# A change to a kernel

A Trainium2 kernel in raw Bass. Each change is traced through the code before it is run; then its result is given, and at the end why.

## The inputs

The reference program's inputs, by name, type and shape:

~~~text
L0_attn_u: float32 [2, 4096, 512]
L0_attn_in_proj_w: float32 [2320, 512]
L0_attn_conv_w: float32 [1280, 4]
L0_attn_conv_b: float32 [1280]
L0_attn_dt_bias: float32 [16]
L0_attn_A_log: float32 [16]
L0_attn_D: float32 [16]
L0_attn_norm_w: float32 [1024]
L0_attn_out_proj_w: float32 [512, 1024]
L0_ffn_fast_b: float32 [16, 16]
L0_ffn_w_fc: float32 [2048, 512]
L0_ffn_w_proj: float32 [512, 2048]
L0_ffn_u: float32 [2048, 16]
L0_ffn_v: float32 [16, 512]
L0_ffn_gate: float32 []
~~~

## The kernel

This version passes the check below. Parts that the changes do not touch are left out, as marked.

~~~python
from contextlib import ExitStack
import concourse.bass as bass
from concourse import mybir
P = 128
F32 = mybir.dt.float32
F32R = mybir.dt.float32r
ALU = mybir.AluOpType
ACT = mybir.ActivationFunctionType
BATCH = 2
SEQ = 4096
DM = 512
KD = DM // P
HEADS = 16
HD = 64
DI = HEADS * HD
NST = 128
TAPS = 4
HIST = TAPS - 1
MX = (DI + 2 * NST) // P
PAIRS = MX // 2
# ... lines 21 to 23 left out
RANK = 16
TOK = 256
CH = TOK // P
# ... lines 27 to 30 left out
NQ = HEADS // QUAD
W_ZX = 2 * DI + 2 * NST
W_ALL = W_ZX + HEADS
Z0, X0, DT0 = 0, DI, W_ZX
G2 = DI // 512
# ... lines 36 to 38 left out
        self.sem, self.per_unit = sem, per_unit
class Unit:
    def __init__(self, it, b):
        self.it, self.b = it, b
        self.n = it * 2 + b
    def back(self, k):
        return Unit(self.it - k // 2, self.b) if k % 2 == 0 else Unit(
            self.it - (k - self.b + 1) // 2, 1 - self.b)
    def ahead(self, k):
        return Unit(self.it + (self.b + k) // 2, (self.b + k) % 2)
    def exists(self):
        return not isinstance(self.n, int) or 0 <= self.n < UNITS
def wait(eng, signal, unit, k):
    value = unit.n * signal.per_unit + k
    if isinstance(value, int) and value <= 0:
        return
    eng.wait_ge(signal.sem, value)
# ... lines 56 to 63 left out
def mm3(pe, out, parts_l, parts_r, first=True, last=True):
    n = len(parts_l[0])
    combos = [(0, 0), (0, 1), (1, 0)]
    ins = None
    for k in range(n):
        for j, (a, b) in enumerate(combos):
            ins = pe.matmul(out, parts_l[a][k], parts_r[b][k],
                            start=first and k == 0 and j == 0, stop=last and k == n - 1 and j == 2)
    return ins
def inverse_root(pool, out, mean_square, eps_t, power_t, unit, added, ready):
    pool.tensor_tensor(out, mean_square, eps_t, ALU.add).then_inc(added.sem, 1)
    wait(pool, added, unit, 1)
    pool.tensor_tensor(out, out, power_t, ALU.pow).then_inc(ready.sem, 1)
def phase1(nc, x, w_in, conv_w, conv_b, dt_bias, a_log, d_skip, ident_d, tri_d, yg):
    with ExitStack() as ctx:
        def sb(name, shape, dt=F32):
            return ctx.enter_context(nc.sbuf_tensor(name, shape, dt))
# ... lines 81 to 84 left out
        def sig(name, per_unit):
            return Signal(sem(name), per_unit)
        w_hi = sb("w_hi", [P, KD, W_ALL], F32R)
        w_lo = sb("w_lo", [P, KD, W_ALL], F32R)
        x_in = sb("x_in", [P, 2, CH, DM])
# ... lines 90 to 92 left out
        raw = sb("raw", [P, 2, MX, TOK + HIST])
        acc = sb("acc", [P, MX, TOK])
        bcT = sb("bcT", [P, 2, 2, TOK])
# ... lines 96 to 105 left out
        ident = sb("ident", [P, P])
        tri = sb("tri", [P, P])
        ones = sb("ones", [P, P])
        sel = sb("sel", [48, HEADS], F32R)
        acsT = sb("acsT", [48, 2, TOK], F32R)
        st = sb("st", [P, 2, CH, 6])
        mv = sb("mv", [P, 2, CH, 2])
        rstd = sb("rstd", [P, 2, CH])
        eps_t = sb("eps_t", [P, CH])
        pace = sb("pace", [P, 1])
        power_t = sb("power_t", [P, CH])
        v = sb("v", [P, 2, CH, HEADS])
        nabs = sb("nabs", [P, 2, CH, HEADS])
        ex = sb("ex", [P, 2, CH, HEADS])
        ln1p = sb("ln1p", [P, 2, CH, HEADS])
        dt = sb("dt", [P, 2, CH, HEADS])
        a = sb("a", [P, 2, CH, HEADS])
# ... lines 123 to 129 stand in the diff
        ps_t = ps("ps_t")
        ps_x = [ps(f"ps_x{i}") for i in range(2)]
        ps_b = [ps(f"ps_b{i}") for i in range(2)]
# ... lines 133 to 135 left out
        c_load = sem("c_load")
        w_hi_done = sem("w_hi_done")
        w_lo_done = sem("w_lo_done")
        setup = sem("setup")
# ... lines 140 to 143 left out
        with nc.Block() as block:
            @block.sync
            def _(sp):
                for k in range(KD):
                    if k >= 2:
                        sp.wait_ge(w_lo_done, k - 1)
                    sp.dma_start(stage(k), w_in[k * P:(k + 1) * P, :]).then_inc(w_load[k % 2], 16)
# ... lines 151 to 157 stand in the diff
                             allow_slow_non_contiguous=True).then_inc(c_load, 16)
            @block.scalar
            def _(act):
# ... lines 161 to 163 left out
                act.wait_ge(c_load, 16 * 7)
                act.activation(neg_a[:, 0, :], neg_a[:, 0, :], ACT.Exp).then_inc(setup_act, 1)
            @block.vector
            def _(dve):
                dve.memset(state[:, :, :], 0.0).then_inc(setup, 1)
                dve.memset(raw[:, :, :, 0:HIST], 0.0).then_inc(setup, 1)
                dve.memset(ones[:, :], 1.0).then_inc(setup, 1)
                dve.memset(acsT[:, :, :].bitcast(F32), 0.0).then_inc(setup, 1)
                dve.memset(sel[:, :].bitcast(F32), 0.0).then_inc(setup, 1)
                dve.memset(eps_t[:, :], LN_EPS).then_inc(setup, 1)
                dve.memset(power_t[:, :], -0.5).then_inc(setup, 1)
                dve.wait_ge(setup, 7)
                for k in range(KD):
                    dve.wait_ge(w_hi_done, k + 1)
                    dve.tensor_tensor(w_lo[:, k, :], stage(k), w_hi[:, k, :].bitcast(F32),
                                      ALU.subtract).then_inc(w_lo_done, 1)
                dve.wait_ge(c_load, 16 * 7)
                dve.tensor_copy(sel[0:HEADS, :], ident[0:HEADS, 0:HEADS]).then_inc(setup, 1)
                dve.tensor_copy(sel[32:32 + HEADS, :], ident[32:32 + HEADS, 32:32 + HEADS]).then_inc(setup, 1)
                dve.wait_ge(setup_act, 1)
                dve.tensor_scalar(neg_a[:, 0, :], neg_a[:, 0, :], -1.0, None, ALU.mult).then_inc(setup, 1)
        x_loaded = [sig(f"x_loaded{b}", 8) for b in range(2)]
        ln_step = sig("ln_step", 4)
        rstd_eps = sig("rstd_eps", 1)
        rstd_ready = sig("rstd_ready", 1)
        xn_ready = sig("xn_ready", 2)
        xnT_ps = sig("xnT_ps", 2)
# ... lines 191 to 196 stand in the diff
        dt_ln = sig("dt_ln", 1)
        dt_ready = sig("dt_ready", 1)
        a_ready = sig("a_ready", 1)
        cum_ps = sig("cum_ps", 1)
        cum_step = sig("cum_step", 4)
        cum_ready = sig("cum_ready", 1)
# ... lines 203 to 209 stand in the diff
        x_tok_ready = sig("x_tok_ready", PAIRS)
        z_ps = sig("z_ps", CH * G2)
        zs_ready = sig("zs_ready", CH * G2)
# ... lines 213 to 215 left out
        seg_ready = sig("seg_ready", CH * NQ)
        e_ready = sig("e_ready", CH * NQ)
        s_ready = sig("s_ready", CH * NQ)
        off_ps = sig("off_ps", CH * G2)
        y_off = sig("y_off", CH * G2)
        st_ps = sig("st_ps", CH * G2)
        st_decayed = sig("st_decayed", CH)
        st_added = sig("st_added", CH * G2)
        intra_ps = sig("intra_ps", CH * NQ)
        y_intra = sig("y_intra", CH * G2)
        xdt_ready = sig("xdt_ready", CH)
        xdd_ready = sig("xdd_ready", CH)
        xd_ready = sig("xd_ready", CH)
        y_skip = sig("y_skip", CH)
        y_ready = sig("y_ready", CH)
# ... lines 231 to 240 stand in the diff
            @block.sync
            def _(sp):
                def load(u):
                    if u.exists():
                        wait(sp, xn_ready, u.back(2), CH)
                        sp.dma_start(x_in[:, u.b, :, :], x_v[u.b, u.it]).then_inc(x_loaded[u.b].sem, 16)
                def step(u):
                    load(u.ahead(2))
                    for c in range(CH):
                        wait(sp, y_ready, u, c + 1)
                        sp.dma_start(yg_v[u.b, u.it, c], y[:, c, :]).then_inc(y_stored[c].sem, 16)
                for n in range(2):
                    load(Unit(0, 0).ahead(n))
                over_units(sp, step)
                for c in range(CH):
                    sp.wait_ge(y_stored[c].sem, 16 * UNITS)
            @block.gpsimd
            def _(pool):
                def ln_root(u):
                    if u.exists():
                        wait(pool, ln_step, u, 4)
                        wait(pool, xn_ready, u.back(2), CH)
                        inverse_root(pool, rstd[:, u.b, :], mv[:, u.b, :, 1], eps_t[:, :],
# ... lines 264 to 269 stand in the diff
                        pool.tensor_tensor(
                            xd[:, :].rearrange("p (h d) -> p h d", d=HD),
# ... lines 272 to 278 stand in the diff
            @block.tensor
            def _(pe):
                def x_free(u, use):
                    j = X_ORDER.index(use) - 2
                    w = u if j >= 0 else u.back(1)
                    kind, i = X_ORDER[j % NX]
                    wait(pe, X_FREED[kind], w, i + 1)
                def transpose_xn(u):
                    if not u.exists():
                        return
# ... lines 289 to 295 stand in the diff
                            ins = pe.transpose(ps_t[:, k * P:(k + 1) * P], xn[:, c, k * P:(k + 1) * P],
                                               ident[:, :])
                        ins.then_inc(xnT_ps.sem, 1)
                def xn_parts(c0, n):
                    return [[t[:, k, c0:c0 + n] for k in range(KD)] for t in (xnT_hi, xnT_lo)]
                def w_parts(c0, n):
                    return [[t[:, k, c0:c0 + n] for k in range(KD)] for t in (w_hi, w_lo)]
# ... lines 303 to 312 stand in the diff
                    for m in (2 * i, 2 * i + 1):
                        ins = mm3(pe, bank[:, (m % 2) * TOK:(m % 2 + 1) * TOK],
                                  w_parts(X0 + m * P, P), xn_parts(0, TOK))
                    ins.then_inc(x_ps.sem, 1)
                def cumulate(u):
                    x_free(u, ("cum", 0))
                    wait(pe, a_ready, u, 1)
                    bank = x_bank(u, ("cum", 0))
                    a_u = a[:, u.b, :, :].rearrange("p c h -> p (c h)")
                    pe.matmul(bank[:, 0:CH * HEADS], tri[:, :], a_u, start=True, stop=True)
                    pe.matmul(bank[:, 32:32 + CH * HEADS], ones[:, :], a_u, start=True, stop=True)
                    for c in range(CH):
                        ins = pe.matmul(bank[0:HEADS, (c + 1) * P:(c + 2) * P], a[:, u.b, c, :], tri[:, :],
                                        start=True, stop=True)
                    ins.then_inc(cum_ps.sem, 1)
                def project_z(u, i):
                    x_free(u, ("z", i))
                    c, g = divmod(i, G2)
# ... lines 331 to 350 stand in the diff
                    return ps_y[(c * 5 + i) % 2]
                def c_dot_b(u, c):
                    if c == 0:
                        wait(pe, xc_ready, u, PAIRS)
                    wait(pe, st_added, u, G2 * c - 1)
                    s = slice(c * P, (c + 1) * P)
# ... lines 357 to 365 stand in the diff
                                        acsT[:, u.b, c * P:(c + 1) * P], start=True, stop=True)
                    ins.then_inc(bc_ps.sem, 1)
                def off_diagonal(u, c, g):
                    wait(pe, st_added, u.back(1 + 1), 2 * G2) if c == 0 else None
                    wait(pe, st_added, u, G2 * c)
                    if g == 1:
                        wait(pe, cbm_ready, u, c + 1)
                    pe.matmul(y_bank(c, 1 + g)[:, :], bcT[:, u.b, 1, c * P:(c + 1) * P],
                              state[:, u.b, g * 512:(g + 1) * 512], start=True, stop=True
                              ).then_inc(off_ps.sem, 1)
                def new_state(u, c, g):
                    wait(pe, y_off, u, G2 * c + g + 1)
                    wait(pe, xdd_ready, u, c + 1)
                    if c == 0 and g == 0:
                        wait(pe, x_tok_ready, u, PAIRS)
                    pe.matmul(y_bank(c, 3 + g)[:, :], b_tok[:, u.b, c, :], xdd[:, g * 512:(g + 1) * 512],
                              start=True, stop=True).then_inc(st_ps.sem, 1)
                def intra(u, c, q):
                    if q % 2 == 0:
                        wait(pe, y_intra, u, G2 * c + q // 2)
# ... lines 386 to 390 left out
                        o = (hh % 8) * HD
                        ins = pe.matmul(ps_i[:, o:o + HD], e_buf[:, q % 2, h, :],
                                        xdt[:, hh * HD:(hh + 1) * HD], start=True, stop=True)
# ... lines 394 to 401 stand in the diff
                    intra(u, c, 0)
                    broadcast(u, c, 2)
                    intra(u, c, 1)
                    new_state(u, c, 0)
                    broadcast(u, c, 3)
# ... lines 407 to 410 left out
                def step(u):
                    n = u.ahead(1)
# ... lines 413 to 448 stand in the diff
            def _(act):
                def xn_high(u):
                    if not u.exists():
# ... lines 452 to 458 stand in the diff
                def softplus(u):
                    wait(act, dt_nabs, u, 1)
                    act.activation(ex[:, u.b], nabs[:, u.b], ACT.Exp).then_inc(dt_ex.sem, 1)
                    wait(act, dt_ex, u, 1)
                    act.activation(ln1p[:, u.b], ex[:, u.b], ACT.Ln, bias=1.0).then_inc(dt_ln.sem, 1)
                def exp_cum(u):
                    wait(act, cum_ready, u, 1)
                    act.activation(ecum[:, u.b], cum[:, u.b], ACT.Exp).then_inc(ecum_ready.sem, 1)
                def raw_copy(u, i):
                    wait(act, x_ps, u, i + 1)
                    wait(act, hist_done, u.back(2), 1)
# ... lines 470 to 477 stand in the diff
                def x_tok_copy(u, i):
# ... lines 479 to 489 stand in the diff
                    wait(act, z_ps, u, i + 1)
                    wait(act, y_ready, u.back(2), CH)
# ... lines 492 to 497 stand in the diff
                        ins = act.activation(e_buf[:, q % 2, h, :], ps_b[q % 2][:, h * P:(h + 1) * P],
                                             ACT.Relu, bias=cum[:, u.b, 0, c, q * QUAD + h:q * QUAD + h + 1],
                                             scale=-1.0)
                    ins.then_inc(seg_ready.sem, 1)
                    wait(act, seg_ready, u, c * NQ + q + 1)
                    act.activation(e_buf[:, q % 2], e_buf[:, q % 2], ACT.Exp, scale=-1.0
                                   ).then_inc(e_ready.sem, 1)
# ... lines 505 to 550 stand in the diff
                def heads(t):
# ... lines 552 to 568 stand in the diff
                        dve.tensor_scalar(xn[:, c, :], x_in[:, b, c, :], mv[:, b, c, 0:1],
                                          rstd[:, b, c:c + 1], ALU.subtract, ALU.mult
                                          ).then_inc(xn_ready.sem, 1)
                def xn_low(u):
                    if not u.exists():
                        return
                    for c in range(CH):
                        wait(dve, hi_ready, u, c + 1)
                        dve.tensor_tensor(xnT_lo[:, :, c * P:(c + 1) * P],
# ... lines 578 to 589 stand in the diff
                def dt_second(u):
                    b = u.b
                    wait(dve, dt_ln, u, 1)
                    dve.scalar_tensor_tensor(dt[:, b], v[:, b], 0.0, ln1p[:, b], ALU.max, ALU.add
                                             ).then_inc(dt_ready.sem, 1)
                    wait(dve, dt_ready, u, 1)
                    dve.tensor_tensor(a[:, b], dt[:, b], neg_a[:, :, :].to_broadcast([P, CH, HEADS]),
                                      ALU.mult).then_inc(a_ready.sem, 1)
                def cum_copy(u):
                    b = u.b
                    bank = x_bank(u, ("cum", 0))
                    acs = bank[:, 0:CH * HEADS].rearrange("p (c h) -> p c h", c=CH)
                    tot = bank[:, 32:32 + CH * HEADS].rearrange("p (c h) -> p c h", c=CH)
                    accT = bank[0:HEADS, P:P + TOK]
                    wait(dve, cum_ps, u, 1)
                    dve.tensor_copy(cum[:, b, 0], acs).then_inc(cum_step.sem, 1)
                    dve.tensor_copy(acsT[0:HEADS, b, :], accT).then_inc(cum_step.sem, 1)
                    dve.tensor_copy(cum[:, b, 2], tot).then_inc(cum_step.sem, 1)
                    wait(dve, cum_step, u, 1)
                    dve.tensor_tensor(cum[:, b, 1], tot, cum[:, b, 0], ALU.subtract
                                      ).then_inc(cum_step.sem, 1)
                    wait(dve, cum_step, u, 2)
                    dve.tensor_tensor(acsT[32:32 + HEADS, b, :], accT, acsT[0:HEADS, b, :].bitcast(F32),
# ... lines 613 to 639 stand in the diff
                    b = u.b
                    wait(dve, cb_ps, u, c + 1)
                    wait(dve, intra_ps, u, c * NQ)
                    wait(dve, st_ps, u, G2 * c)
                    dve.tensor_tensor(cbm[:, c, :], ps_y[(c * 5) % 2][:, 0:P], tri[:, :], ALU.mult
                                      ).then_inc(cbm_ready.sem, 1)
                    if c == 0:
                        wait(dve, x_tok_ready, u, PAIRS)
                        wait(dve, ecum_ready, u, 1)
                    dve.tensor_tensor(heads(xdt[:, :]), heads(x_tok[:, b, c, :]), per_head(dt[:, b, c, :]),
                                      ALU.mult).then_inc(xdt_ready.sem, 1)
                    wait(dve, xdt_ready, u, c + 1)
                    dve.tensor_tensor(heads(xdd[:, :]), heads(xdt[:, :]), per_head(ecum[:, b, 1, c, :]),
                                      ALU.mult).then_inc(xdd_ready.sem, 1)
# ... lines 654 to 660 left out
                def from_state(u, c, g):
                    wait(dve, off_ps, u, G2 * c + g + 1)
# ... lines 663 to 669 left out
                def decay_state(u, c):
                    wait(dve, off_ps, u, G2 * c + 2)
                    wait(dve, st_added, u, G2 * c)
# ... lines 673 to 675 left out
                def add_state(u, c, g):
                    wait(dve, st_ps, u, G2 * c + g + 1)
# ... lines 678 to 681 left out
                def add_intra(u, c, g):
                    wait(dve, intra_ps, u, c * NQ + 2 * g + 2)
                    wait(dve, y_off, u, G2 * c + g + 1)
                    s = y[:, c, g * 512:(g + 1) * 512]
                    dve.tensor_tensor(s, ps_i[:, :], s, ALU.add).then_inc(y_intra.sem, 1)
                def finish(u, c):
                    wait(dve, xd_ready, u, c + 1)
                    wait(dve, y_intra, u, G2 * c + 2)
                    dve.tensor_tensor(y[:, c, :], y[:, c, :], xd[:, :], ALU.add).then_inc(y_skip.sem, 1)
                    wait(dve, y_skip, u, c + 1)
                    if c == 0:
                        wait(dve, zs_ready, u, CH * G2)
                    dve.tensor_tensor(y[:, c, :], y[:, c, :], zs[:, u.b, c, :], ALU.mult
# ... lines 695 to 710 left out
                    add_intra(u, c, 1)
                    finish(u, c)
# ... lines 713 to 755 stand in the diff
def phase2(nc, x, yg, norm_w, w_out, w_fc, w_proj, u_t, v_lr, fast_bt, gate, ident_d, out):
    with ExitStack() as ctx:
        def sb(name, shape, dt=F32):
            return ctx.enter_context(nc.sbuf_tensor(name, shape, dt))
        def sem(name):
            return ctx.enter_context(nc.semaphore(name))
        def sig(name, per_unit):
            return Signal(sem(name), per_unit)
# ... lines 764 to 772 left out
        yT_hi = sb("yT_hi", [P, MI, TOK], F32R)
# ... lines 774 to 784 left out
        ident = sb("ident2", [P, P])
# ... lines 786 to 790 left out
        st = sb("st2", [P, 2, CH, 6])
        mv = sb("mv2", [P, 2, CH, 2])
# ... lines 793 to 797 left out
        pace = sb("pace2", [P, 1])
        power_t = sb("power2_t", [P, CH])
        rms = sb("rms", [P, 2, CH])
        banks = [ctx.enter_context(nc.psum_tensor(f"q{i}", [P, 512], F32)) for i in range(8)]
        ps_t, ps_u, ps_o, ps_d = banks[0:2], banks[2:4], banks[4:6], banks[6:8]
# ... lines 803 to 832 left out
        with nc.Block() as block:
            @block.sync
            def _(sp):
                sp.dma_start(ident[:, :], ident_d).then_inc(const_in, 16)
                sp.dma_start(gate_b[:, :], gate.partition_broadcast(P)).then_inc(const_in, 16)
                sp.dma_start(vr[:, :], v_lr).then_inc(const_in, 16)
                sp.dma_start(fbt[:, :], fast_bt).then_inc(const_in, 16)
                sp.dma_start(nw[:, :], norm_w.rearrange("(m p) -> p m", p=P),
                             allow_slow_non_contiguous=True).then_inc(const_in, 16)
                for h in range(2):
                    sp.dma_start(u_half[h], u_t[:, h * 1024:(h + 1) * 1024]).then_inc(lr_in, 16)
                for n in range(16):
                    if n >= 2:
                        before = n - 2
                        done = before // 8 * 4 + before % 4 + 1
                        sp.wait_ge(abs_done if before // 4 % 2 == 0 else tern_done, done)
                    if n < 8:
                        sp.dma_start(piece(n), fc_v[n % 4]).then_inc(piece_in[n % 2], 16)
# ... lines 851 to 853 left out
                sp.wait_ge(tern_done, 8)
                sp.dma_start(wo_raw, wo_v).then_inc(wo_in, 16)
# ... lines 856 to 901 left out
            def _(dve):
# ... lines 903 to 907 left out
                def ternary(i, w, src, thresholds):
                    loads = 4 * (i // 4) + 2 + i % 4 // 2 + 1
                    dve.wait_ge(piece_in[i % 2], 16 * loads)
                    dve.tensor_tensor(w, src, thresholds, ALU.is_gt).then_inc(tern_step, 1)
# ... lines 912 to 914 left out
                    dve.tensor_tensor(w, w.bitcast(F32), src, ALU.subtract).then_inc(tern_done, 1)
# ... lines 916 to 922 left out
                for j in range(4):
                    dve.tensor_scalar(half[:, j * 512:(j + 1) * 512], banks[j][:, :], 0.5 / DM, 0.5e-5,
                                      ALU.mult, ALU.max).then_inc(half_done, 1)
# ... lines 926 to 928 left out
                for j in range(4):
                    dve.wait_ge(col_ps, j + 1)
                    dve.tensor_scalar(sfc[:, 4 * j:4 * j + 4],
                                      banks[4 + j][:, :].rearrange("p (i t) -> p i t", i=4)[:, :, 0],
                                      2.0, None, ALU.mult).then_inc(col_read, 1)
# ... lines 934 to 936 left out
                for h in range(2):
# ... lines 938 to 941 left out
                    dve.scalar_tensor_tensor(u_half[h], u_half[h], gate_b[0:RANK, 0:1], rec,
                                             ALU.mult, ALU.mult).then_inc(lr_step, 1)
                    dve.wait_ge(lr_step, n + 2)
                    dve.tensor_scalar(u_half[h], u_half[h], 0.5, None, ALU.mult).then_inc(lr_step, 1)
# ... lines 946 to 959 left out
                dve.tensor_scalar(so[:, :], so[:, :], 2.0, None, ALU.mult).then_inc(half_done, 1)
# ... lines 961 to 977 left out
        ln_step = sig("ln2_step", 4)
# ... lines 979 to 983 left out
        xT_ps = sig("x2T_ps", CH)
# ... lines 985 to 1000 left out
        with nc.Block() as block:
            @block.sync
            def _(sp):
                def load(u):
                    if not u.exists():
                        return
                    wait(sp, yT_ps, u.back(2), 4)
                    wait(sp, rms_step, u.back(2), 4)
                    sp.dma_start(y_in[:, u.b], y_v[u.it, u.b]).then_inc(y_loaded[u.b].sem, 16)
                    wait(sp, out_ready, u.back(2), CH)
                    sp.dma_start(x1[:, u.b], x_v[u.it, u.b]).then_inc(xr_loaded[u.b].sem, 16)
                def step(u):
                    for c in range(CH):
                        wait(sp, out_ready, u, c + 1)
                        sp.dma_start(out_v[u.it, u.b, c], o_buf[:, c, :]).then_inc(stored[c].sem, 16)
# ... lines 1016 to 1019 left out
                for c in range(CH):
                    sp.wait_ge(stored[c].sem, 16 * UNITS)
# ... lines 1022 to 1037 left out
            def _(pe):
# ... lines 1039 to 1096 left out
                def step(u):
                    n = u.ahead(1)
                    more = n.exists()
# ... lines 1100 to 1122 left out
            def _(act):
# ... lines 1124 to 1144 left out
                def step(u):
                    n = u.ahead(1)
                    more = n.exists()
# ... lines 1148 to 1161 left out
            def _(dve):
# ... lines 1163 to 1193 left out
                def normalise(u):
                    b = u.b
                    for c in range(CH):
                        wait(dve, x1_ready, u, c + 1)
                        dve.bn_stats(st[:, b, c, :], x1[:, b, c, :]).then_inc(ln_step.sem, 1)
                    wait(dve, ln_step, u, CH)
                    dve.memset(pace[:, :], 0.0)
                    for c in range(CH):
                        dve.bn_aggr(mv[:, b, c, :], st[:, b, c, :]).then_inc(ln_step.sem, 1)
                    wait(dve, rstd_ready, u, 1)
                    wait(dve, xT_ps, u.back(1), CH)
                    for c in range(CH):
                        dve.tensor_scalar(xn[:, c, :], x1[:, b, c, :], mv[:, b, c, 0:1],
                                          rstd[:, b, c:c + 1], ALU.subtract, ALU.mult
                                          ).then_inc(xn_ready.sem, 1)
# ... lines 1209 to 1214 left out
                def split_low_rank(u):
                    src = ps_o[0][0:RANK, 0:TOK]
# ... lines 1217 to 1239 left out
                def step(u):
                    n = u.ahead(1)
                    more = n.exists()
# ... lines 1243 to 1310 left out
~~~

## The check

Each version is built for the chip and then run in the instruction-level simulator with its race detector on. The run must end, and the outputs must be finite and agree with the reference within bounds. A version can fail by a data race, a semaphore race, a deadlock, NaN or inf, wrong values, a read of memory that it has not written, or a refusal by the build. The simulator fills memory that was never written with NaN and refuses most reads of bytes that still belong to an earlier tile. The race detector takes semaphore waits and drains, with what follows from them, as order. Queue order serves between TensorE's matmuls and transposes, except in the row-tile case below; on another engine it does not order a compute instruction's write after an earlier compute instruction's read, whatever the distance. It also counts as data races, when nothing orders them, two engines on one PSUM bank and 32-partition quadrant, reads included; two matmuls from different row tiles of one tiling mode into one bank and quadrant; and two Pool instructions in which different Q7 cores both read or both write the same 16 partitions, the cores being counted from each operand's start partition. A wait on an engine's compute instruction covers its earlier compute instructions. Most reads of SBUF or PSUM bytes last written under another tensor's name are refused, padding included.

## Change 1, to the kernel above

~~~diff
--- before.py
+++ after.py
@@ -123,7 +123,8 @@
         cum = sb("cum", [P, 2, 3, CH, HEADS])
         ecum = sb("ecum", [P, 2, 3, CH, HEADS])
         neg_a = sb("neg_a", [P, 1, HEADS])
-        bias_dt = sb("bias_dt", [P, 1, HEADS])
+        bias_dt = sb("bias_dt", [HEADS, 1])
+        vT = sb("vT", [HEADS, TOK])
         d_b = sb("d_b", [P, HEADS])
         cw = sb("cw", [P, MX, TAPS])
         cb = sb("cb", [P, MX])
@@ -151,7 +152,7 @@
                 sp.dma_start(ident[:, :], ident_d).then_inc(c_load, 16)
                 sp.dma_start(tri[:, :], tri_d).then_inc(c_load, 16)
                 sp.dma_start(neg_a[:, 0, :], a_log.partition_broadcast(P)).then_inc(c_load, 16)
-                sp.dma_start(bias_dt[:, 0, :], dt_bias.partition_broadcast(P)).then_inc(c_load, 16)
+                sp.dma_start(bias_dt[:, :], dt_bias.unsqueeze(1)).then_inc(c_load, 16)
                 sp.dma_start(d_b[:, :], d_skip.partition_broadcast(P)).then_inc(c_load, 16)
                 sp.dma_start(cw[:, :, :], conv_w.rearrange("(m p) k -> p m k", p=P)).then_inc(c_load, 16)
                 sp.dma_start(cb[:, :], conv_b.rearrange("(m p) -> p m", p=P),
@@ -191,6 +192,8 @@
         hi_ready = sig("hi_ready", 2)
         lo_ready = sig("lo_ready", 2)
         dt_ps = sig("dt_ps", 1)
+        dt_vT = sig("dt_vT", 1)
+        vT_ps = sig("vT_ps", 1)
         dt_v = sig("dt_v", 1)
         dt_nabs = sig("dt_nabs", 1)
         dt_ex = sig("dt_ex", 1)
@@ -203,7 +206,8 @@
         ecum_ready = sig("ecum_ready", 1)
         x_ps = sig("x_ps", PAIRS)
         raw_ready = sig("raw_ready", PAIRS)
-        conv_step = sig("conv_step", MX * TAPS)
+        tap_ready = sig("tap_ready", PAIRS)
+        conv_step = sig("conv_step", MX * (TAPS - 1))
         hist_done = sig("hist_done", 1)
         xc_ready = sig("xc_ready", PAIRS)
         xT_ps = sig("xT_ps", PAIRS)
@@ -231,10 +235,11 @@
         y_stored = [sig(f"y_stored{c}", 16) for c in range(CH)]
         x_v = x.rearrange("b (i c p) d -> b i p c d", c=CH, p=P)
         yg_v = yg.rearrange("b (i c p) d -> b i c p d", c=CH, p=P)
-        X_ORDER = [("dt", 0), ("x", 0), ("x", 1), ("cum", 0), ("x", 2), ("x", 3), ("x", 4),
-                   ("z", 0), ("z", 1), ("z", 2), ("z", 3)]
+        X_ORDER = [("dt", 0), ("z", 0), ("z", 1), ("z", 2), ("z", 3), ("x", 0), ("x", 1), ("x", 2),
+                   ("cum", 0), ("x", 3), ("x", 4)]
         NX = len(X_ORDER)
-        X_FREED = {"dt": dt_v, "x": raw_ready, "cum": cum_ready, "z": zs_ready}
+        X_FREED = {"dt": dt_vT, "x": tap_ready, "cum": cum_ready, "z": zs_ready}
+        XT_BANK = [ps_t, ps_b[0], ps_b[1], ps_t, ps_b[0]]
         def x_bank(u, use):
             return ps_x[(u.b * NX + X_ORDER.index(use)) % 2]
         with nc.Block() as block:
@@ -264,6 +269,8 @@
                                      power_t[:, :], u, rstd_eps, rstd_ready)
                 def step(u):
                     for c in range(CH):
+                        if c == 1:
+                            ln_root(u.ahead(2))
                         if c == 0:
                             wait(pool, x_tok_ready, u, PAIRS)
                         wait(pool, y_skip, u, c)
@@ -272,7 +279,6 @@
                             x_tok[:, u.b, c, :].rearrange("p (h d) -> p h d", d=HD),
                             d_b[:, :].unsqueeze(2).to_broadcast([P, HEADS, HD]),
                             ALU.mult).then_inc(xd_ready.sem, 1)
-                    ln_root(u.ahead(2))
                 ln_root(Unit(0, 0))
                 ln_root(Unit(0, 1))
                 over_units(pool, step)
@@ -289,7 +295,7 @@
                     for c in range(CH):
                         wait(pe, xn_ready, u, c + 1)
                         if c == 0:
-                            wait(pe, x_tok_ready, u.back(1), PAIRS)
+                            wait(pe, x_tok_ready, u.back(2), 4)
                         else:
                             wait(pe, lo_ready, u, c)
                         for k in range(KD):
@@ -303,10 +309,14 @@
                 def project_dt(u):
                     x_free(u, ("dt", 0))
                     wait(pe, lo_ready, u, CH)
-                    for c in range(CH):
-                        ins = mm3(pe, x_bank(u, ("dt", 0))[:, c * HEADS:(c + 1) * HEADS],
-                                  xn_parts(c * P, P), w_parts(DT0, HEADS))
-                    ins.then_inc(dt_ps.sem, 1)
+                    mm3(pe, x_bank(u, ("dt", 0))[0:HEADS, 0:TOK], w_parts(DT0, HEADS),
+                        xn_parts(0, TOK)).then_inc(dt_ps.sem, 1)
+                def transpose_dt(u):
+                    wait(pe, dt_vT, u, 1)
+                    for c in range(CH):
+                        ins = pe.transpose(ps_t[:, c * HEADS:(c + 1) * HEADS], vT[:, c * P:(c + 1) * P],
+                                           ident[0:HEADS, 0:HEADS])
+                    ins.then_inc(vT_ps.sem, 1)
                 def project_x(u, i):
                     x_free(u, ("x", i))
                     bank = x_bank(u, ("x", i))
@@ -331,20 +341,23 @@
                     mm3(pe, x_bank(u, ("z", i))[:, :], xn_parts(c * P, P),
                         w_parts(Z0 + g * 512, 512)).then_inc(z_ps.sem, 1)
                 def transpose_x(u, i):
+                    bank = XT_BANK[i]
                     if i == 0:
-                        wait(pe, lo_ready, u, CH)
+                        wait(pe, dt_v, u.ahead(1), 1)
+                    elif i < 3:
+                        wait(pe, seg_ready, u, i)
                     else:
-                        wait(pe, x_tok_ready, u, i)
+                        wait(pe, x_tok_ready, u, i - 2)
                     wait(pe, xc_ready, u, i + 1)
                     if i < PAIRS - 1:
                         for c in range(CH):
                             for m in range(2):
                                 o = (c * 2 + m) * P
-                                ins = pe.transpose(ps_t[:, o:o + P], acc[:, 2 * i + m, c * P:(c + 1) * P],
+                                ins = pe.transpose(bank[:, o:o + P], acc[:, 2 * i + m, c * P:(c + 1) * P],
                                                    ident[:, :])
                     else:
                         for c in range(CH):
-                            ins = pe.transpose(ps_t[:, c * P:(c + 1) * P], bcT[:, u.b, 0, c * P:(c + 1) * P],
+                            ins = pe.transpose(bank[:, c * P:(c + 1) * P], bcT[:, u.b, 0, c * P:(c + 1) * P],
                                                ident[:, :])
                     ins.then_inc(xT_ps.sem, 1)
                 def y_bank(c, i):
@@ -357,9 +370,13 @@
                     pe.matmul(y_bank(c, 0)[:, 0:P], bcT[:, u.b, 0, s], bcT[:, u.b, 1, s],
                               start=True, stop=True).then_inc(cb_ps.sem, 1)
                 def broadcast(u, c, q):
+                    if not u.exists():
+                        return
                     wait(pe, seg_ready, u, c * NQ + q - 1)
                     if c == 0 and q == 0:
                         wait(pe, cum_ready, u, 1)
+                    if c == 0 and q == 2:
+                        wait(pe, x_tok_ready, u, PAIRS)
                     for h in range(QUAD):
                         ins = pe.matmul(ps_b[q % 2][:, h * P:(h + 1) * P],
                                         sel[:, q * QUAD + h:q * QUAD + h + 1].to_broadcast([48, P]),
@@ -394,8 +411,9 @@
                     ins.then_inc(intra_ps.sem, 1)
                 def scan(u, c, fill):
                     c_dot_b(u, c)
-                    broadcast(u, c, 0)
-                    broadcast(u, c, 1)
+                    if c:
+                        broadcast(u, c, 0)
+                        broadcast(u, c, 1)
                     fill(0)
                     off_diagonal(u, c, 0)
                     off_diagonal(u, c, 1)
@@ -413,36 +431,42 @@
                     more = n.exists()
                     if more:
                         project_dt(n)
+                    for i in range(CH * G2):
+                        if more:
+                            project_z(n, i)
+                            if i == 0:
+                                transpose_dt(n)
+                        transpose_x(u, i)
+                    transpose_x(u, 4)
                     def fill0(k):
                         if more:
                             project_x(n, k)
-                            if k == 1:
-                                cumulate(n)
                     def fill1(k):
                         if more:
                             project_x(n, 2 + k)
-                            if k == 1:
+                            if k == 0:
+                                cumulate(n)
+                            else:
                                 project_x(n, 4)
                     scan(u, 0, fill0)
                     scan(u, 1, fill1)
                     if more:
-                        for i in range(CH * G2):
-                            project_z(n, i)
-                            transpose_x(n, i)
-                        transpose_x(n, 4)
+                        broadcast(n, 0, 0)
+                        broadcast(n, 0, 1)
                         transpose_xn(n.ahead(1))
                 u0 = Unit(0, 0)
                 transpose_xn(u0)
                 project_dt(u0)
-                project_x(u0, 0)
-                project_x(u0, 1)
-                cumulate(u0)
-                for i in range(2, PAIRS):
-                    project_x(u0, i)
                 for i in range(CH * G2):
                     project_z(u0, i)
-                    transpose_x(u0, i)
-                transpose_x(u0, 4)
+                    if i == 0:
+                        transpose_dt(u0)
+                for i in range(PAIRS):
+                    if i == 3:
+                        cumulate(u0)
+                    project_x(u0, i)
+                broadcast(u0, 0, 0)
+                broadcast(u0, 0, 1)
                 transpose_xn(u0.ahead(1))
                 over_units(pe, step)
             @block.scalar
@@ -452,7 +476,7 @@
                         return
                     for c in range(CH):
                         wait(act, xnT_ps, u, c + 1)
-                        wait(act, z_ps, u.back(1), CH * G2)
+                        wait(act, x_ps, u.back(1), PAIRS)
                         act.activation(xnT_hi[:, :, c * P:(c + 1) * P],
                                        ps_t[:, :].rearrange("p (k t) -> p k t", k=KD),
                                        ACT.Copy).then_inc(hi_ready.sem, 1)
@@ -470,8 +494,17 @@
                     act.activation(raw[:, u.b, 2 * i:2 * i + 2, HIST:HIST + TOK],
                                    x_bank(u, ("x", i))[:, :].rearrange("p (m t) -> p m t", m=2),
                                    ACT.Copy).then_inc(raw_ready.sem, 1)
+                    wait(act, xT_ps, u.back(1), min(i + 1, 4))
+                    if i == 4:
+                        wait(act, xc_ready, u.back(1), PAIRS)
+                    for s in range(2):
+                        m = 2 * i + s
+                        ins = act.activation(acc[:, m, :], x_bank(u, ("x", i))[:, s * TOK:(s + 1) * TOK],
+                                             ACT.Identity, bias=cb[:, m:m + 1],
+                                             scale=cw[:, m, TAPS - 1:TAPS])
+                    ins.then_inc(tap_ready.sem, 1)
                 def silu_x(u, i):
-                    wait(act, conv_step, u, 2 * TAPS * (i + 1))
+                    wait(act, conv_step, u, 2 * (TAPS - 1) * (i + 1))
                     src = acc[:, 2 * i:2 * i + 2, :]
                     dst = src if i < PAIRS - 1 else bcT[:, u.b, :, :]
                     act.activation(dst, src, ACT.Silu).then_inc(xc_ready.sem, 1)
@@ -479,11 +512,11 @@
                     wait(act, xT_ps, u, i + 1)
                     if i < PAIRS - 1:
                         act.activation(x_tok[:, u.b, :, i * 256:(i + 1) * 256],
-                                       ps_t[:, :].rearrange("p (c d) -> p c d", c=CH),
+                                       XT_BANK[i][:, :].rearrange("p (c d) -> p c d", c=CH),
                                        ACT.Copy).then_inc(x_tok_ready.sem, 1)
                     else:
                         act.activation(b_tok[:, u.b, :, :],
-                                       ps_t[:, 0:CH * P].rearrange("p (c d) -> p c d", c=CH),
+                                       XT_BANK[i][:, 0:CH * P].rearrange("p (c d) -> p c d", c=CH),
                                        ACT.Copy).then_inc(x_tok_ready.sem, 1)
                 def silu_z(u, i):
                     c, g = divmod(i, G2)
@@ -492,6 +525,8 @@
                     act.activation(zs[:, u.b, c, g * 512:(g + 1) * 512], x_bank(u, ("z", i))[:, :],
                                    ACT.Silu).then_inc(zs_ready.sem, 1)
                 def decay(u, c, q):
+                    if not u.exists():
+                        return
                     wait(act, bc_ps, u, c * NQ + q + 1)
                     wait(act, intra_ps, u, c * NQ + q - 1)
                     for h in range(QUAD):
@@ -505,46 +540,46 @@
                 def step(u):
                     n = u.ahead(1)
                     more = n.exists()
-                    decay(u, 0, 0)
-                    if more:
+                    for i in range(PAIRS):
+                        silu_x(u, i)
+                        if i:
+                            x_tok_copy(u, i - 1)
+                        if more and i < CH * G2:
+                            silu_z(n, i)
+                    x_tok_copy(u, 4)
+                    decay(u, 0, 2)
+                    if more:
+                        raw_copy(n, 0)
+                    decay(u, 0, 3)
+                    if more:
+                        raw_copy(n, 1)
                         softplus(n)
-                    decay(u, 0, 1)
-                    if more:
-                        raw_copy(n, 0)
-                    decay(u, 0, 2)
-                    decay(u, 0, 3)
-                    if more:
-                        raw_copy(n, 1)
-                        exp_cum(n)
                     decay(u, 1, 0)
                     decay(u, 1, 1)
                     if more:
                         raw_copy(n, 2)
                     decay(u, 1, 2)
+                    if more:
+                        exp_cum(n)
                     decay(u, 1, 3)
                     if more:
                         raw_copy(n, 3)
                         raw_copy(n, 4)
-                        silus(n)
-                def silus(n):
-                    for i in range(CH * G2):
-                        silu_x(n, i)
-                        silu_z(n, i)
-                        if i:
-                            x_tok_copy(n, i - 1)
-                    silu_x(n, 4)
-                    x_tok_copy(n, 3)
-                    x_tok_copy(n, 4)
-                    xn_high(n.ahead(1))
+                        decay(n, 0, 0)
+                        decay(n, 0, 1)
+                        xn_high(n.ahead(1))
                 u0 = Unit(0, 0)
                 xn_high(u0)
+                for i in range(CH * G2):
+                    silu_z(u0, i)
                 softplus(u0)
-                raw_copy(u0, 0)
-                raw_copy(u0, 1)
-                exp_cum(u0)
-                for i in range(2, PAIRS):
+                for i in range(PAIRS):
                     raw_copy(u0, i)
-                silus(u0)
+                    if i == 2:
+                        exp_cum(u0)
+                decay(u0, 0, 0)
+                decay(u0, 0, 1)
+                xn_high(u0.ahead(1))
                 over_units(act, step)
             @block.vector
             def _(dve):
@@ -552,17 +587,21 @@
                     return t.rearrange("p (h d) -> p h d", d=HD)
                 def per_head(t, n=HEADS):
                     return t.unsqueeze(2).to_broadcast([P, n, HD])
+                def statistics(u):
+                    if not u.exists():
+                        return
+                    b = u.b
+                    dve.wait_ge(x_loaded[b].sem, (u.it + 1) * 16)
+                    for c in range(CH):
+                        dve.bn_stats(st[:, b, c, :], x_in[:, b, c, :]).then_inc(ln_step.sem, 1)
+                    wait(dve, ln_step, u, CH)
+                    dve.memset(pace[:, :], 0.0)
+                    for c in range(CH):
+                        dve.bn_aggr(mv[:, b, c, :], st[:, b, c, :]).then_inc(ln_step.sem, 1)
                 def normalise(u):
                     if not u.exists():
                         return
                     b = u.b
-                    dve.wait_ge(x_loaded[b].sem, (u.it + 1) * 16)
-                    for c in range(CH):
-                        dve.bn_stats(st[:, b, c, :], x_in[:, b, c, :]).then_inc(ln_step.sem, 1)
-                    wait(dve, ln_step, u, CH)
-                    dve.memset(pace[:, :], 0.0)
-                    for c in range(CH):
-                        dve.bn_aggr(mv[:, b, c, :], st[:, b, c, :]).then_inc(ln_step.sem, 1)
                     wait(dve, rstd_ready, u, 1)
                     wait(dve, xnT_ps, u.back(1), CH)
                     for c in range(CH):
@@ -578,12 +617,15 @@
                                           ps_t[:, :].rearrange("p (k t) -> p k t", k=KD),
                                           xnT_hi[:, :, c * P:(c + 1) * P].bitcast(F32), ALU.subtract
                                           ).then_inc(lo_ready.sem, 1)
+                def dt_bias(u):
+                    wait(dve, dt_ps, u, 1)
+                    dve.tensor_scalar(vT[:, :], x_bank(u, ("dt", 0))[0:HEADS, 0:TOK], bias_dt[:, 0:1], None,
+                                      ALU.add).then_inc(dt_vT.sem, 1)
                 def dt_first(u):
                     b = u.b
-                    wait(dve, dt_ps, u, 1)
-                    dve.tensor_tensor(v[:, b], x_bank(u, ("dt", 0))[:, 0:CH * HEADS].rearrange(
-                        "p (c h) -> p c h", c=CH), bias_dt[:, :, :].to_broadcast([P, CH, HEADS]), ALU.add
-                        ).then_inc(dt_v.sem, 1)
+                    wait(dve, vT_ps, u, 1)
+                    dve.tensor_copy(v[:, b], ps_t[:, 0:CH * HEADS].rearrange("p (c h) -> p c h", c=CH)
+                                    ).then_inc(dt_v.sem, 1)
                     wait(dve, dt_v, u, 1)
                     dve.scalar_tensor_tensor(nabs[:, b], v[:, b], -1.0, v[:, b], ALU.mult, ALU.min
                                              ).then_inc(dt_nabs.sem, 1)
@@ -613,27 +655,20 @@
                                       ALU.subtract).then_inc(cum_ready.sem, 1)
                 def convolve(u, i):
                     b = u.b
-                    wait(dve, raw_ready, u, i + 1)
-                    if i == 0:
-                        wait(dve, xc_ready, u.back(1), PAIRS)
-                        wait(dve, xT_ps, u.back(1), PAIRS - 1)
-                    k0 = i * 2 * TAPS
-                    for j in range(TAPS):
-                        tap = TAPS - 1 - j
+                    wait(dve, tap_ready, u, i + 1)
+                    k0 = i * 2 * (TAPS - 1)
+                    for j in range(TAPS - 1):
+                        tap = TAPS - 2 - j
                         for s in range(2):
                             m = 2 * i + s
-                            src = raw[:, b, m, tap:tap + TOK]
-                            if j == 0:
-                                ins = dve.tensor_scalar(acc[:, m, :], src, cw[:, m, tap:tap + 1],
-                                                        cb[:, m:m + 1], ALU.mult, ALU.add)
-                            else:
+                            if j:
                                 wait(dve, conv_step, u, k0 + 2 * j + s - 1)
-                                ins = dve.scalar_tensor_tensor(acc[:, m, :], src, cw[:, m, tap:tap + 1],
-                                                               acc[:, m, :], ALU.mult, ALU.add)
-                            ins.then_inc(conv_step.sem, 1)
+                            dve.scalar_tensor_tensor(acc[:, m, :], raw[:, b, m, tap:tap + TOK],
+                                                     cw[:, m, tap:tap + 1], acc[:, m, :],
+                                                     ALU.mult, ALU.add).then_inc(conv_step.sem, 1)
                 def keep_history(u):
                     b = u.b
-                    wait(dve, conv_step, u, MX * TAPS)
+                    wait(dve, conv_step, u, MX * (TAPS - 1))
                     dve.tensor_copy(raw[:, b, :, 0:HIST], raw[:, b, :, TOK:TOK + HIST]
                                     ).then_inc(hist_done.sem, 1)
                 def prepare(u, c):
@@ -713,43 +748,47 @@
                 def step(u):
                     n = u.ahead(1)
                     more = n.exists()
+                    if more:
+                        dt_bias(n)
+                    convolve(u, 3)
+                    if more:
+                        dt_first(n)
+                    convolve(u, 4)
+                    keep_history(u)
                     def fill0(k):
                         if not more:
                             return
                         if k == 0:
-                            dt_first(n)
+                            statistics(n.ahead(1))
                         elif k == 1:
+                            convolve(n, 0)
+                        else:
                             dt_second(n)
-                        else:
-                            convolve(n, 0)
-                            cum_copy(n)
                     def fill1(k):
                         if not more:
                             return
                         if k == 0:
                             convolve(n, 1)
                         elif k == 1:
+                            normalise(n.ahead(1))
+                            cum_copy(n)
+                        else:
                             convolve(n, 2)
-                        else:
-                            convolve(n, 3)
-                            convolve(n, 4)
-                            keep_history(n)
                     scan(u, 0, fill0)
                     scan(u, 1, fill1)
                     if more:
-                        normalise(n.ahead(1))
                         xn_low(n.ahead(1))
                 u0 = Unit(0, 0)
+                statistics(u0)
                 normalise(u0)
                 xn_low(u0)
+                dt_bias(u0)
                 dt_first(u0)
                 dt_second(u0)
-                convolve(u0, 0)
-                convolve(u0, 1)
+                statistics(u0.ahead(1))
+                for i in range(3):
+                    convolve(u0, i)
                 cum_copy(u0)
-                for i in range(2, PAIRS):
-                    convolve(u0, i)
-                keep_history(u0)
                 normalise(u0.ahead(1))
                 xn_low(u0.ahead(1))
                 over_units(dve, step)
~~~

### Trace

1. The diff, hunk by hunk.
 - `bias_dt` becomes `[HEADS, 1]` and `vT [HEADS, TOK]` is new; the bias DMA changes shape.
 - Signals `dt_vT`, `vT_ps` and `tap_ready` are new; `conv_step` falls to MX*3 = 30 per unit.
 - `X_ORDER`, `X_FREED` and `XT_BANK` change, touching ps_x, ps_t and ps_b.
 - Pool: `ln_root(u.ahead(2))` moves ahead of c == 1.
 - PE: the `transpose_xn` wait, `project_dt`, `transpose_dt`, `transpose_x`, the `broadcast` guards, `scan` and `step`.
 - ACT: the `xn_high` wait, the first tap in `raw_copy`, `silu_x` counts, copy banks, `decay` guard, `step`.
 - DVE: `statistics` split off, `dt_bias`, `dt_first`, three-tap `convolve`, `step`.

2. Constants and loads. DI = 1024, so MX = 10 and PAIRS = 5. With TOK = 256 and SEQ = 4096 there are 16 iterations of 2 batches, so units run n = 0..31. `bias_dt[:, :]` is filled by the DMA under its own name; its c_load increment is still one of seven, and `dve.wait_ge(c_load, 16 * 7)` precedes the units. The nested `def dt_bias(u)` lives in the Vector function, so the sync block still sees the argument. Closed.

3. ps_x rotation. NX = 11 and `j = index - 2`. dt (0) waits for x3 of the previous unit, tap_ready 4; z0 for x4, tap_ready 5; z1 for dt_vT; z2 and z3 for zs_ready 1 and 2; x0 and x1 for zs_ready 3 and 4; x2 for tap_ready 1; cum for tap_ready 2; x3 for tap_ready 3; x4 for cum_ready. Does PE issue in that order? In `step`: project_dt, four project_z, project_x 0, 1, 2, cumulate, 3, 4. Yes. The unit offset `u.b * NX` is odd, so alternation continues across units. tap_ready follows both ACT reads of the bank. Closed by the order match.

4. New dt path. `project_dt` writes 16 partitions by 256 columns; DVE adds the per-partition bias into vT; PE transposes two [16,128] blocks into ps_t columns 0..31. Is vT overwritten while PE reads the previous unit's? `dt_bias(n)` waits for `dt_ps`, issued by PE after the previous `transpose_dt`, and such a wait covers earlier PE work. ps_t was last read by `xn_low(n)`, and project_dt waited `lo_ready, u, CH`. Closed.

5. ps_t and ps_b in `transpose_x`. i = 0 writes ps_t after `wait(pe, dt_v, u.ahead(1), 1)`, the DVE read of the dt columns. i = 1 writes ps_b[0] after seg_ready 1, i = 2 ps_b[1] after seg_ready 2, i = 3 ps_t after x_tok_ready 1, i = 4 ps_b[0] after x_tok_ready 2. The later `broadcast(u, 0, 2)` waits `x_tok_ready, u, PAIRS`. `transpose_xn(u+2)` waits x_tok_ready 4 of u, which covers the copy of i = 3. The Trainium skill warns that two engines in one bank and quadrant at once raise PSUM_COLLISION; these waits keep PE away from ACT and DVE. Closed for banks, but the i = 0 wait names the next unit, which needs its own count.

6. Count of dt_v. The only increment is in `dt_first`, one per call. Calls: `dt_first(u0)` in the prologue, and in `step` only under `if more:`, for n = u.ahead(1). First trip, u.n = 0: the wait value is 1*1 + 1 = 2; dt_v stands at 1 after the prologue and the step's `dt_first(n)` makes 2. Middle, u.n = 15: value 17, supplied by dt_first of unit 16. Last, u.n = 31: `u.ahead(1)` has it = 16, b = 0, n = 32, so the value is 33.

7. Does anything skip the wait at u.n = 31? `wait` returns only for `value <= 0`; 33 passes through to `eng.wait_ge`. `transpose_x` has no `exists()` guard, and PE's `step` calls `transpose_x(u, i)` outside `if more:`. On DVE the last step has `more` false, so `dt_first` is skipped and dt_v ends at 32. `over_units` is not printed, but a step with `more` false has a unit number that is an integer, and this wait then follows it. PE therefore stops at `transpose_x(31, 0)` for ever.

8. What depends on it: xT_ps for unit 31 never rises, so ACT stalls in `x_tok_copy(31, 0)`, x_tok_ready stays short, `prepare` on DVE and `xd` on Pool stall, y_ready does not come, and sync's load/store queue waits. The run cannot end.

9. Could something fail before that? acc: `raw_copy(n, i)` writes after `xT_ps, u.back(1), min(i+1, 4)`, so PE's transposes of pair i are done; pair 4 waits xc_ready 5. raw history: `keep_history` is waited by `hist_done, u.back(2)` before raw_copy, and tap_ready carries that to DVE; three taps per m give 6 per pair, and `silu_x` waits 6(i+1). Counts agree.

10. mv and x_in: `statistics(u+2)` waits `x_loaded`, whose DMA waited xn_ready of u, so it follows normalise's reads. Pool's `ln_root(u+2)` needs `statistics` in fill0(0), issued before `finish(u, 0)`; Pool has already issued xd for c = 0 by then. `normalise` follows in fill1. No cycle.

11. ps_b hand-over: `broadcast(n, 0, 0)` waits seg_ready at n*per_unit - 1, the last-but-one decay of u, which used ps_b[0]; `broadcast(n, 0, 1)` waits the last one. xnT_hi: `xn_high(n+1)` waits `x_ps, n, PAIRS`, and z and dt precede x on PE, so all readers of xnT are done. x_tok: `silu_z(n, 0)` waits y_ready of u.back(1) before `x_tok_copy(u, 0)`, covering the readers two units back. Nothing found earlier.

12. Weighing: the earlier units trace cleanly, and the printed lines put an unsatisfiable wait of 33 against a total of 32 in PE's last step on every schedule. The forecast is a hang in the last unit.

Verdict before the run: it deadlocks (chance of passing: 4 in 100).

### Result

The version deadlocked.

~~~text
DeadlockException: Deadlock detected!
simulate(): machine quiescent with 13 timeline(s) still parked — deadlock:
  The program has branches, so an instruction said to be still to come may never run.
  Core 0: PE is stuck at I-2475 (EventSemaphore, just before kernel.py:356): dt_v (Sem119) is 32 and must be >= 33. Everything found on this core that adds to it has run; DVE I-4616 (TensorCopy, kernel.py:627) is the last in program order.
  Core 0: PL is stuck at I-304 (EventSemaphore, just before kernel.py:277): x_tok_ready (Sem136) is 155 and must be >= 160. ACT I-3527 (Activation, kernel.py:514) would add 1, but ACT is stuck at it; 4 more instructions would add to it.
  Core 0: ACT
~~~

## Trying a fix

Step 7 found it: PE's `dt_v` is 32 and needs 33, asked by `transpose_x(31, 0)`; Pool's 155 against 160 follows. The text is cut at ACT. The wait needs an existence test; other printed `ahead` calls are guarded.

~~~diff
--- before.py
+++ after.py
@@ -344,5 +344,6 @@
                     bank = XT_BANK[i]
                     if i == 0:
-                        wait(pe, dt_v, u.ahead(1), 1)
+                        if u.ahead(1).exists():
+                            wait(pe, dt_v, u.ahead(1), 1)
                     elif i < 3:
                         wait(pe, seg_ready, u, i)
~~~

Only unit 31 loses the wait, and it has no next unit to put dt columns in `ps_t`. Its earlier readers stay ordered: `transpose_x(30, 0)` waited for `dt_v` 32, and `broadcast(30, 0, 2)` waited for all five copies of unit 30. Counts do not change. The remaining risk is a fault in the last unit's tail or in phase 2, which the hang kept from running; the printed tail traces cleanly. Chance of passing: 88 in 100.

The patched version passed the check.

The run confirms that the existence test cures the fault: all 32 units and phase 2 finish under the check, though not run on a chip. It adds no order and gives up neither an overlap nor a part of the change; units 0 to 30 keep the wait. At unit 31 `ps_t` stays ordered by waits that PE passed earlier. No other printed place needs the same test.

## Why change 1 failed

The deciding rule comes from the code: a wait for at least a count above the semaphore's final total never passes. Before the change, `transpose_x` waited at `i == 0` for its own unit's `lo_ready`, and `step` called it for `n` under `if more:`, so its waits never named a unit past the last.

A chip would hang too (not run); the Trainium skill's page on debugging hangs lists an unsatisfiable semaphore wait as a usual cause.

The trace in hindsight. The forecast was right, and steps 6 and 7 decided it. Step 8's chain through ACT and Pool also matches. Step 7 rested partly on the unprinted `over_units`; the result settles that the last step runs with this wait in it.

Step 11's argument for `x_tok` does not reach the last step, where `silu_z(n, 0)` is skipped; there the order comes from `silu_z(31, 0)` in the step before, which waited for `y_ready` of unit 29. Step 3 calls the unit offset `u.b * NX` odd; it is 0 for batch 0 and 11 for batch 1, and the banks keep alternating.

To carry over. When a wait is moved to the next unit's signal in a software-pipelined loop, evaluate it at the last unit and compare the demanded value with the total of increments that the prologue and the guarded code actually issue.
